# Rescheduling the attention maximum pass into the tail of the first FFN, and the handover from FFN to attention

A Trainium2 kernel in raw Bass, reviewed for correctness before it was run.

## The reference

~~~python
import numpy as np
import jax
import jax.numpy as jnp
def _softmax(x, axis=-1):
    return jax.nn.softmax(x, axis=axis)
def _gelu(x):
    return jax.nn.gelu(x, approximate=True)
def _silu(x):
    return jax.nn.silu(x)
def _sigmoid(x):
    return jax.nn.sigmoid(x)
def _layernorm(x, axis=-1, eps=1e-05):
    m = jnp.mean(x, axis=axis, keepdims=True)
    v = jnp.var(x, axis=axis, keepdims=True)
    return (x - m) / jnp.sqrt(v + eps)
def _scatter_add(tgt, idx, src, axis=0):
    return tgt.at[idx].add(src)
def _segment_sum(src, seg, n):
    return jax.ops.segment_sum(src, seg, n)
kernel_name = 'mk_macaron_d1_jaxref_r4_a49bb4'
def setup_inputs(seed: int=0):
    np.random.seed(seed)
    _w = jnp.asarray
    def _L0_attn_setup():
        import jax, jax.numpy as jnp
        import numpy as np
        B, T, D, H = (4, 512, 256, 16)
        HD = D // H
        EPS = 1e-05
        NEG = 10000000000.0
        key = jax.random.key(seed)
        k1, k2, k3 = jax.random.split(key, 3)
        return {'target': jax.random.normal(k1, (B, T, D), dtype=jnp.float32), 'w_qkv': jax.random.normal(k2, (D, 3 * D), dtype=jnp.float32) * 0.02, 'w_proj': jax.random.normal(k3, (D, D), dtype=jnp.float32) * (0.02 / np.sqrt(24.0)), 'b_proj': jnp.zeros((D,), dtype=jnp.float32), 'ln_gamma': jnp.ones((D,), dtype=jnp.float32), 'ln_beta': jnp.zeros((D,), dtype=jnp.float32)}
    _L0_attn_in = _L0_attn_setup()
    def _L0_ffn_setup():
        import jax, jax.numpy as jnp
        import numpy as np
        B, T, D_IN, D_OUT = (4, 512, 256, 256)
        N_EXPERTS, N_ACTIVE = (8, 2)
        key = jax.random.key(seed)
        k1, k2, k3, k4, k5 = jax.random.split(key, 5)
        s_in = 1.0 / np.sqrt(D_IN)
        x = jax.random.normal(k1, (B, T, D_IN), dtype=jnp.float32)
        w_router = jax.random.uniform(k2, (N_EXPERTS, D_IN), jnp.float32, -s_in, s_in)
        b_router = jax.random.uniform(k3, (N_EXPERTS,), jnp.float32, -s_in, s_in)
        w_experts = jax.random.uniform(k4, (N_EXPERTS, D_OUT, D_IN), jnp.float32, -s_in, s_in)
        b_experts = jax.random.uniform(k5, (N_EXPERTS, D_OUT), jnp.float32, -s_in, s_in)
        return {'x': x, 'w_router': w_router, 'b_router': b_router, 'w_experts': w_experts, 'b_experts': b_experts}
    _L0_ffn_in = _L0_ffn_setup()
    _d = {'L0_attn_target': _L0_attn_in['target'], 'L0_attn_w_qkv': _L0_attn_in['w_qkv'], 'L0_attn_w_proj': _L0_attn_in['w_proj'], 'L0_attn_b_proj': _L0_attn_in['b_proj'], 'L0_attn_ln_gamma': _L0_attn_in['ln_gamma'], 'L0_attn_ln_beta': _L0_attn_in['ln_beta'], 'L0_ffn_w_router': _L0_ffn_in['w_router'], 'L0_ffn_b_router': _L0_ffn_in['b_router'], 'L0_ffn_w_experts': _L0_ffn_in['w_experts'], 'L0_ffn_b_experts': _L0_ffn_in['b_experts']}
    _x0 = _d['L0_attn_target']
    _d['L0_attn_target'] = jax.random.normal(jax.random.fold_in(jax.random.key(seed), 1), (4, 1024, 256), dtype=_x0.dtype)
    del _x0
    return _d
def reference(L0_attn_target, L0_attn_w_qkv, L0_attn_w_proj, L0_attn_b_proj, L0_attn_ln_gamma, L0_attn_ln_beta, L0_ffn_w_router, L0_ffn_b_router, L0_ffn_w_experts, L0_ffn_b_experts):
    def _L0_attn_ref(target, w_qkv, w_proj, b_proj, ln_gamma, ln_beta):
        import jax, jax.numpy as jnp
        import numpy as np
        B, T, D, H = (4, 512, 256, 16)
        HD = D // H
        EPS = 1e-05
        NEG = 10000000000.0
        b, t, d = target.shape
        resid = target
        qkv = target @ w_qkv
        q, k, v = jnp.split(qkv, 3, axis=-1)
        q = q.reshape(b, t, H, HD).transpose(0, 2, 1, 3)
        k = k.reshape(b, t, H, HD).transpose(0, 2, 1, 3)
        v = v.reshape(b, t, H, HD).transpose(0, 2, 1, 3)
        scores = jnp.einsum('bhqd,bhkd->bhqk', q, k) * (1.0 / np.sqrt(HD))
        causal = (jnp.arange(t)[:, None] >= jnp.arange(t)[None, :]).astype(scores.dtype)
        scores = scores * causal - (1.0 - causal) * NEG
        attn = jax.nn.softmax(scores, axis=-1)
        out = jnp.einsum('bhqk,bhkd->bhqd', attn, v)
        out = out.transpose(0, 2, 1, 3).reshape(b, t, d)
        proj = out @ w_proj + b_proj
        x = proj + resid
        mu = jnp.mean(x, axis=-1, keepdims=True)
        var = jnp.var(x, axis=-1, keepdims=True)
        return (x - mu) * jax.lax.rsqrt(var + EPS) * ln_gamma + ln_beta
    def _L0_ffn_ref(x, w_router, b_router, w_experts, b_experts):
        import jax, jax.numpy as jnp
        import numpy as np
        B, T, D_IN, D_OUT = (4, 512, 256, 256)
        N_EXPERTS, N_ACTIVE = (8, 2)
        gamma = jax.nn.softmax(jnp.einsum('btd,ed->bte', x, w_router) + b_router, axis=-1)
        _, expert_ids = jax.lax.top_k(gamma, N_ACTIVE)
        mask = (expert_ids[..., None] == jnp.arange(N_EXPERTS)).any(axis=-2)
        y_all = jnp.einsum('btd,eod->bteo', x, w_experts) + b_experts
        y = jnp.einsum('bte,bteo->bto', mask.astype(x.dtype), y_all)
        return y
    x = L0_attn_target
    x = x + 0.5 * _L0_ffn_ref(_layernorm(x, axis=-1), L0_ffn_w_router, L0_ffn_b_router, L0_ffn_w_experts, L0_ffn_b_experts)
    x = x + _L0_attn_ref(_layernorm(x, axis=-1), L0_attn_w_qkv, L0_attn_w_proj, L0_attn_b_proj, L0_attn_ln_gamma, L0_attn_ln_beta)
    x = x + 0.5 * _L0_ffn_ref(_layernorm(x, axis=-1), L0_ffn_w_router, L0_ffn_b_router, L0_ffn_w_experts, L0_ffn_b_experts)
    return x
_drawn_inputs = setup_inputs
def setup_inputs(seed=0):
    import zlib
    import numpy as np
    out = dict(_drawn_inputs(seed))
    spreads = {'L0_attn_b_proj': (0.0, 0.1),
     'L0_attn_ln_gamma': (1.0, 0.2),
     'L0_attn_ln_beta': (0.0, 0.1)}
    factors = {'L0_attn_w_qkv': 8.0, 'L0_attn_w_proj': 8.0}
    for name, (base, spread) in spreads.items():
        noise = np.random.default_rng([zlib.crc32(name.encode()), seed]).standard_normal(out[name].shape)
        drawn = base * np.exp(spread * noise) if base else spread * noise
        out[name] = jnp.asarray(drawn.astype(out[name].dtype))
    for name, factor in factors.items():
        out[name] = (out[name] * factor).astype(out[name].dtype)
    return out
~~~

## The kernel before

This version passed the check below.

Parts that the change does not touch are left out, as marked.

~~~python
from contextlib import ExitStack
import concourse.bass as bass
import numpy as np
from concourse import mybir
F32 = mybir.dt.float32
F32R = mybir.dt.float32r
BF16 = mybir.dt.bfloat16
ALU = mybir.AluOpType
ACT = mybir.ActivationFunctionType
AX = mybir.AxisListType
ds = bass.ds
P = 128
BATCH, SEQ, D = 4, 1024, 256
TOK = BATCH * SEQ
NT = TOK // P
DK = D // P
NE = 8
HEADS, HD = 16, 16
CH = 512
TPC = CH // P
NCH = TOK // CH
EPS = 1e-5
GH = 4
HGS = HEADS // GH
NG = BATCH * HGS
KT = SEQ // P
SLOT = 32
SCALE = HD ** -0.5
MASKED = -1.0e30
ROWS = 6 * HD
MROWS = ROWS + 3
PARTS = ((0, 3), (3, 2), (5, 1))
EPIECES = NE * D // CH
WBANKS = 1 + EPIECES * DK
EARLY = {NCH - 4: range(1, 8), NCH - 3: range(1, 8), NCH - 2: range(8), NCH - 1: range(16)}
EARLY_FROM = {c: sum(len(EARLY[b]) for b in EARLY if b < c) for c in (*EARLY, NCH)}
FIRST = (39, 42, 47, 50)
CREDIT = 8
INVERT_AT = 30
MAXIMA = (3, 3, 2, 3, 5, 4, 4, 3, 4, 3, 4, 1)
FIRST_MAXIMA = (6, 3, 2, 3, 5, 4, 4, 3, 4, 3, 4, 1)
LAST_MAXIMA = (3, 3, 2, 2, 3, 3, 3, 3, 2, 1, 0, 0)
MAXIMUM_FIRST = (1, 1, 1, 1, 0, 0, 1, 1, 1, 0, 0, 1)
BEHIND = -2
PRODUCTS = ((0, 0), (1, 2), (3, 1), (6, 1), (8, 2), (8, 1), (0, 0), (7, 2), (8, 1), (0, 0), (2, 1), (0, 1))
def at(events):
    return max(events, 0) + CREDIT if isinstance(events, int) else events + CREDIT
class Group:
    def __init__(self, turn, u):
        self.turn, self.u = turn, u
# ... lines 51 to 57 left out
def build(nc, x, w_qkv, w_proj, b_proj, ln_gamma, ln_beta, w_router, b_router, w_experts, b_experts, out):
# ... lines 59 to 61 left out
    s.q_parts = nc.dram_tensor("q_parts", (3, D, TOK), BF16).ap()
    s.k_parts = nc.dram_tensor("k_parts", (3, D, TOK), BF16).ap()
    s.att_num = nc.dram_tensor("att_num", (D, TOK), F32).ap()
    s.att_rec = nc.dram_tensor("att_rec", (HEADS, TOK), F32).ap()
# ... lines 66 to 72 left out
    with ExitStack() as ctx:
        def sb(name, shape, dt=F32, scope=ctx):
            return scope.enter_context(nc.sbuf_tensor(name, shape, dt))
# ... lines 76 to 92 left out
        s.banks = [ctx.enter_context(nc.psum_tensor(f"bank{n}", [P, CH], F32)) for n in range(8)]
# ... lines 94 to 119 left out
def ffn(nc, s, ctx, a, first):
# ... lines 121 to 128 left out
    def sem(name):
        every.append(ctx.enter_context(nc.semaphore(f"{tag}_{name}")))
        return every[-1]
    q = Signals()
    if first:
        def once(name):
            return ctx.enter_context(nc.semaphore(name))
# ... lines 136 to 244 left out
    def inverse_std(act, m, mv_, log_, out_ln, n_ag, n_lg, n_rc):
        act.wait_ge(n_ag, at(m + 1))
        act.activation(log_[:], mv_[:, :, 1:2], ACT.Ln, bias=s.eps[:, 0:1]).then_inc(n_lg, 1)
        act.wait_ge(n_lg, at(m + 1))
        act.activation(out_ln[:, :, 0:1], log_[:], ACT.Exp, scale=-0.5).then_inc(n_rc, 1)
# ... lines 250 to 271 left out
    def ring_wait(pe, c, i):
        if i >= 4:
            pe.wait_ge(q.combined, at(32 * c + 2 * (i - 3) if exists(c) else 32 * NCH))
            if not exists(c):
                pe.wait_ge(q.qk_rest, at(4 * (c - 2) + (i - 16) + 1))
        else:
            pe.wait_ge(q.combined, at(32 * (c - 1) + 2 * (13 + i)))
            if first:
                pe.wait_ge(q.qk_rest, at(4 * (c - 2) + i + 1))
    def sync(sp):
        if first:
# ... lines 283 to 311 left out
        def store_parts(m):
            for j in range(4):
                dst = (s.q_parts, s.k_parts)[j // 2]
                sp.wait_ge(q.qk_lo, at(4 * m + j + 1))
                sp.dma_start(dst[:, (j % 2) * P:(j % 2 + 1) * P, ds(CH * m, CH)].rearrange("a p n -> p a n"),
                             part[j][:]).then_inc(q.stored[j], 16)
        def slot(c, par, nth):
            if first:
# ... lines 320 to 323 left out
                if isinstance(c, int) and c == NCH - 1:
                    sp.wait_ge(q.ffn_bank, at(16 * (NCH - 1)))
                    a.load_part(sp, Group(0, 1), True)
                    sp.wait_ge(q.ffn_bank, at(16 * NCH))
                    a.load_part(sp, Group(0, 1), False)
                    a.place_maxima(sp, Group(0, 0))
                if exists(c - 1):
                    store_parts(c - 1)
            else:
                if exists(c + 3):
                    load_attention(c + 3, 1 - par)
                if isinstance(c, int) and c == last_slot:
                    for t in range(TPC):
                        if t < TPC - 1:
                            sp.wait_ge(q.x_ready, at(TPC * c + t + 1))
                        else:
                            sp.wait_ge(q.closing, at(3))
                        sp.dma_start(s.out[:, row(c, t), :], s.xs[:, row(c, t), :]).then_inc(q.written, 16)
                else:
# ... lines 343 to 359 left out
        else:
            sp.wait_ge(q.written, at(16 * (NCH - 1 + TPC)))
    def gpsimd(pool):
        if first:
# ... lines 364 to 373 left out
        def clear_masks():
            for par in range(2):
                pool.memset(mask[par][:], 0.0).then_inc(q.mask_zero, 1)
        def add_tiles(c, which):
            for t in which:
                pool.wait_ge(q.combined, at(8 * (TPC * c + t) + 8))
                pool.sem_inc(q.apart, 1)
                pool.tensor_tensor(s.xs[:, row(c, t), :].rearrange("p a d -> p (a d)"), acc[t % 2][0][:],
                                   acc[t % 2][1][:], ALU.add).then_inc(q.x_ready, 1)
        def low_parts(m):
            for j in range(4):
                pool.wait_ge(q.qk_mid, at(4 * m + j + 1))
                pool.tensor_tensor(part[j][:, 2, :], rest[j % 2][:], part[j][:, 1, :],
                                   ALU.subtract).then_inc(q.qk_lo, 1)
        def add_bias(m):
            pool.wait_ge(q.resid_ready, at(m + 1))
            pool.wait_ge(q.xa_ready, at(2 * m))
            wide = s.bproj[:].unsqueeze(1).broadcast_to([P, TPC, D])
            pool.tensor_tensor(residb[:], resid[:], wide, ALU.add).then_inc(q.resid_bias, 1)
        def shift_x(m):
# ... lines 394 to 401 left out
            pool.wait_ge(q.scaled, at(m + 1))
            pool.wait_ge(q.x_shifted, at(m + 1))
            pool.sem_inc(q.apart, 1)
            pool.tensor_tensor(s.xs[:, tiles(m), :], yg[:], xb[:], ALU.add).then_inc(q.x2_ready, 1)
        def slot(c, par, nth):
            if first:
                if exists(c):
                    add_tiles(c, range(TPC))
                if isinstance(c, int) and c == NCH:
                    pool.wait_ge(q.qk_lo, at(4 * (NCH - 1)))
                    pool.wait_ge(q.ffn_bank, at(16 * NCH))
                    a.ones_keys(pool, 1, 3)
                    pool.wait_ge(q.v_bank, at(2 * NCH))
                    a.ones_keys(pool, 2, 4)
                    a.ones_values(pool, 1, 5)
                if exists(c - 1):
                    low_parts(c - 1)
                if isinstance(c, int) and c == 3:
                    a.ready_group0(pool)
            else:
                if exists(c + 2):
                    affine_add(c + 2)
                add_tiles(c, (0, 1))
                if exists(c + 3):
                    add_bias(c + 3)
                    shift_x(c + 3)
                add_tiles(c, (2,) if isinstance(c, int) and c == last_slot else (2, 3))
        if first:
            clear_masks()
# ... lines 431 to 446 left out
        if first:
            pool.wait_ge(q.qk_bank, at(4 * NCH))
    def scalar(act):
        def weights_hi(banks):
# ... lines 451 to 458 left out
        def split_hi(m, par):
            act.wait_ge(q.turned, at(m + 1))
            act.wait_ge(q.ffn_bank, at(16 * (m - 1)))
            for h in range(DK):
                act.activation(xt[par][0][:, h, :], pt[h][:], ACT.Copy).then_inc(q.hi_ready, 1)
        def logits_out(m):
            act.wait_ge(q.router_done, at(m + 1))
            act.wait_ge(q.logits_turned, at(m))
            act.activation(logits_t[:], pr[0:NE, :], ACT.Identity, bias=s.brouter[:, 0:1]).then_inc(q.logits_ready, 1)
        def mask_out(m, par):
            act.wait_ge(q.mask_turned, at(m + 1))
            act.wait_ge(q.bias_done, at(2 * (m - 1)))
            act.activation(mask_t[par][:], pr_b[:], ACT.Copy).then_inc(q.maskt_ready, 1)
        def bias_out(c, pair):
            act.wait_ge(q.bias_done, at(2 * c + pair + 1))
            act.wait_ge(q.combined, at(8 * (TPC * (c - 1) + 2 * pair + 2)))
            act.activation(ybias[pair][:].rearrange("p t d -> p (t d)"), pb[:], ACT.Copy).then_inc(q.bias_ready, 1)
        def spread(m):
            act.wait_ge(q.xh_ready, at(m))
# ... lines 478 to 483 left out
        def spread2(m):
            inverse_std(act, m, mv2, std2, s.ln2[:, tiles(m), :], q.aggr2, q.std2, q.rstd2)
        def norm2(m):
            act.wait_ge(q.norm2, at(m + 1))
            act.wait_ge(q.turned2, at(m))
            act.sem_inc(q.apart, 1)
            normalize(act, xh2, xs_tile(m), ln2_of(m), q.xh2_ready)
        def split2(m):
            act.wait_ge(q.turned2, at(m + 1))
            act.wait_ge(q.v_bank, at(2 * m))
# ... lines 494 to 498 left out
        def v_out(m):
            for pair in range(2):
                act.wait_ge(q.v_bank, at(2 * m + pair + 1))
                act.sem_inc(q.apart, 1)
                act.activation(s.v_all[:, ds(TPC * m + 2 * pair, 2), :], pt[pair][:].rearrange("p (t d) -> p t d", d=D),
                               ACT.Copy).then_inc(q.v_ready, 1)
        def qk_hi(m, j):
            act.wait_ge(q.qk_bank, at(4 * m + j + 1))
            act.wait_ge(q.stored[j], at(16 * m))
            act.activation(part[j][:, 0, :], ring[j][:], ACT.Copy).then_inc(q.qk_hi, 1)
        def qk_mid(m, j):
            act.wait_ge(q.qk_rest, at(4 * m + j + 1))
            act.activation(part[j][:, 1, :], rest[j % 2][:], ACT.Copy).then_inc(q.qk_mid, 1)
        def residual(m):
            act.wait_ge(q.resid_bias, at(m))
# ... lines 514 to 523 left out
        def slot(c, par, nth):
            if exists(c):
                bias_out(c, 0)
            if first and exists(c - 1) and exists(c):
                spread2(c - 1)
                norm2(c - 1)
            if not first and exists(c + 2):
                norm3(c + 2)
            if exists(c + 1):
# ... lines 533 to 536 left out
            if first and exists(c - 1) and exists(c):
                split2(c - 1)
            if not first and exists(c + 3):
                residual(c + 3)
            if exists(c + 2):
                spread(c + 2)
            if exists(c + 1):
                mask_out(c + 1, 1 - par)
            if exists(c + 2):
                norm(c + 2)
            if first and exists(c - 1):
                v_out(c - 1)
                closing = isinstance(c, int) and c == NCH - 1
                if closing:
                    spread2(c)
                for j in (0, 2):
                    if closing and j:
                        split2(c)
                    qk_hi(c - 1, j)
                    if closing and not j:
                        norm2(c)
                    qk_hi(c - 1, j + 1)
                    qk_mid(c - 1, j)
                    qk_mid(c - 1, j + 1)
        if first:
            nc.scalar.preload_act_table_set("natural_log_exp_and_others")
            act.dma_start(wr_in[:], s.w_router).then_inc(q.router_in, 16)
            act.dma_start(be_in[:], s.b_experts).then_inc(q.bias_in, 16)
            act.dma_start(s.brouter[:], s.b_router).then_inc(q.router_in, 16)
            act.dma_start(wqk_in, s.w_qk).then_inc(q.qk_in, 16)
            act.dma_start(wv_in, s.w_v).then_inc(q.v_in, 16)
            act.wait_ge(q.consts, 3)
            act.activation(unused[:], s.eps[:, 0:1], ACT.Exp)
# ... lines 570 to 606 left out
    def tensor(pe):
        def turn(m):
# ... lines 609 to 611 left out
            elif isinstance(m, int):
                pe.wait_ge(q.xa_ready, at(2 * min(m + 2, NCH)))
            else:
                pe.wait_ge(q.xa_ready, at(2 * (m + 2)))
            pe.wait_ge(q.lo_ready, at(2 * m))
            transpose_chunk(pt, xh).then_inc(q.turned, 1)
        def router(m, par):
            pe.wait_ge(q.lo_ready, at(2 * m + 2))
            pe.wait_ge(q.maskt_ready, at(m))
            if first and isinstance(m, int) and m - 1 in EARLY:
                pe.wait_ge(a.mread, at(EARLY_FROM[m]))
            pair_product(pr[0:NE, :], s.wr, slice(0, NE), xt[par], slice(0, CH), True).then_inc(q.router_done, 1)
        def turn_logits(m):
# ... lines 625 to 630 left out
        def turn_mask(m, par):
            pe.wait_ge(q.mask_ready, at(m + 1))
            nc.tensor.transpose(pr_b[:], mask[par][:].rearrange("p t e -> p (t e)"),
                                s.ident_b[:]).then_inc(q.mask_turned, 1)
        def bias(c, par, pair):
            pe.wait_ge(q.maskt_ready, at(c + 1))
            pe.wait_ge(q.bias_ready, at(2 * c + pair))
            for i in range(2):
                last = nc.tensor.matmul(pb[:, i * D:(i + 1) * D], mask_t[par][:], s.bias_rows[:, 2 * pair + i, :],
                                        start=True, stop=True)
            last.then_inc(q.bias_done, 1)
        def experts(c, par, t, which=range(4)):
            for n in which:
                ring_wait(pe, c, 4 * t + n)
                pair_product(ring[n][:], s.we, slice(n * CH, (n + 1) * CH), xt[par], slice(t * P, (t + 1) * P),
                             False).then_inc(q.ffn_bank, 1)
                if (t, n) == (TPC - 1, 2 if first else 3) and exists(c + 1):
                    turn_mask(c + 1, 1 - par)
                position = early_position(c, t, n)
                if position is not None:
                    if position == 0:
                        pe.wait_ge(a.consts, at(2))
                    if position == EARLY_FROM[c]:
                        pe.wait_ge(q.maskt_ready, at(c + 1))
                    a.first_scores(pe, position, position + 1)
        def turn2(m):
            pe.wait_ge(q.xh2_ready, at(m + 1))
            pe.wait_ge(q.lo_ready, at(2 * min(m + 3, NCH) if isinstance(m, int) else 2 * (m + 3)))
            pe.wait_ge(q.v_ready, at(2 * m))
            transpose_chunk(pt, xh2).then_inc(q.turned2, 1)
        def values(m):
            pe.wait_ge(q.lo2_ready, at(m + 1))
            for pair in range(2):
                for i in range(2):
                    t = 2 * pair + i
                    last = pair_product(pt[pair][:, i * D:(i + 1) * D], s.wv, slice(0, D), xt2r, slice(t * P, (t + 1) * P),
                                        False)
                last.then_inc(q.v_bank, 1)
        def queries_keys(m, c):
            pe.wait_ge(q.lo2_ready, at(m + 1))
            for j in range(4):
                ring_wait(pe, c, 16 + j)
                pair_product(ring[j][:], s.wqk, slice(j * P, (j + 1) * P), xt2r, slice(0, CH),
                             True).then_inc(q.qk_bank, 1)
        def project(m, par, pairs=(0, 1)):
            pe.wait_ge(q.att_ready, at(m + 1))
            pe.wait_ge(q.lo_ready, at(2 * (m - 1) if not isinstance(m, int) or m > 1 else 0))
            pe.wait_ge(q.xa_ready, at(2 * m))
            for pair in pairs:
                for i in range(2):
# ... lines 681 to 685 left out
        def slot(c, par, nth):
            if not first and exists(c + 2) and not (isinstance(c, int) and c == 0):
                project(c + 2, par)
            if first and isinstance(c, int) and c == 0:
                experts(0, 0, 0, (0, 1))
                turn_mask(0, 0)
                experts(0, 0, 0, (2,))
                pe.wait_ge(q.bias_placed, 16 * 3 * TPC)
                bias(0, 0, 0)
                experts(0, 0, 0, (3,))
                pe.wait_ge(q.wqk_lo, 2)
            elif exists(c):
                bias(c, par, 0)
                experts(c, par, 0)
            if exists(c + 1):
                turn(c + 1)
            if exists(c):
                experts(c, par, 1)
            if exists(c + 1):
                router(c + 1, 1 - par)
            if first and exists(c - 1):
                turn2(c - 1)
            if first and not exists(c):
                pe.wait_ge(q.bias_ready, at(2 * NCH))
                a.first_scores(pe, FIRST[0], FIRST[1])
            if exists(c):
                bias(c, par, 1)
                experts(c, par, 2)
            if exists(c + 1):
                turn_logits(c + 1)
            if exists(c):
                experts(c, par, 3)
            if first and exists(c - 1):
                values(c - 1)
                if isinstance(c, int) and c == NCH - 1:
                    a.first_scores(pe, FIRST[0] - 1, FIRST[0])
                if not exists(c):
                    a.first_scores(pe, FIRST[1], FIRST[2])
                queries_keys(c - 1, c)
        def turn_weights(banks):
            for k in banks:
                if k >= 4:
                    pe.wait_ge(q.w_lo, k - 3)
                if k == 0:
                    pe.wait_ge(q.router_in, 2 * 16)
                    for h in range(DK):
                        last = nc.tensor.transpose(ring[0][:, h * NE:(h + 1) * NE], wr_in[:, h * P:(h + 1) * P],
# ... lines 733 to 740 left out
        if first:
# ... lines 742 to 745 left out
            pe.wait_ge(q.w_lo, 1)
            router(0, 0)
            turn_logits(0)
            pe.wait_ge(q.w_lo, WBANKS)
        else:
            def lead(early, block):
                if (early, block) == (1, 10):
                    pe.wait_ge(a.mread, at(a.max_banks))
                    project(0, 0, (0,))
                if (early, block) == (1, 11):
# ... lines 756 to 762 left out
                if (early, block) == (0, 8):
                    router(0, 0)
                if (early, block) == (0, 10):
                    turn_logits(0)
            a.tensor(pe, lead)
            project(2, 0)
            turn_mask(0, 0)
            pe.wait_ge(a.expd, at(a.nexp * NG))
            pe.wait_ge(a.o_copied, at(2 * NG))
        slots(pe, slot)
        if first:
            pe.wait_ge(q.qk_rest, at(4 * (NCH - 1) + 1))
            a.first_scores(pe, FIRST[2], FIRST[3])
            pe.wait_ge(q.v_ready, at(2 * NCH))
            pe.wait_ge(q.qk_rest, at(4 * NCH))
    def vector(dve):
        def weights_lo(banks):
            for k in banks:
                dve.wait_ge(q.w_hi, k + 1)
                if k == 0:
                    src = ring[0][:, 0:DK * NE]
                    hi, lo = (w[:].rearrange("p k e -> p (k e)") for w in s.wr)
                else:
                    n, half = divmod(k - 1, DK)
# ... lines 787 to 798 left out
        def norm(m):
            if first and isinstance(m, int) and m <= 2:
                dve.wait_ge(q.x_in[m], 16)
                dve.sem_inc(q.apart, 1)
# ... lines 803 to 814 left out
        def split_lo(m, par):
            for h in range(DK):
                dve.wait_ge(q.hi_ready, at(2 * m + h + 1))
                dve.tensor_tensor(xt[par][1][:, h, :], pt[h][:], xt[par][0][:, h, :].bitcast(F32),
                                  ALU.subtract).then_inc(q.lo_ready, 1)
        def split2(m):
            dve.wait_ge(q.hi2_ready, at(m + 1))
            dve.wait_ge(q.qk_bank, at(4 * m))
# ... lines 823 to 847 left out
        def combine(c, par, t):
            done = 8 * (TPC * c + t)
            closes = not first and isinstance(c, int) and (c, t) == (last_slot, TPC - 1)
            for n in range(4):
                if closes and n == 3:
                    dve.wait_ge(q.combined, at(done + 6))
                    dve.tensor_tensor(total[:], acc[t % 2][0][:], acc[t % 2][1][:], ALU.add).then_inc(q.closing, 1)
                dve.wait_ge(q.ffn_bank, at(16 * c + 4 * t + n + 1))
                if n == 0:
                    dve.wait_ge(q.bias_ready, at(2 * c + t // 2 + 1))
                    dve.wait_ge(q.mask_ready, at(c + 1))
                    dve.wait_ge(q.x_ready, at(TPC * c + t - 1))
                for i in range(2):
                    dst = acc[t % 2][i]
                    if closes and n == 3:
                        dve.wait_ge(q.closing, at(i + 1))
                        last = s.xs[:, row(c, t), :].rearrange("p a d -> p (a d)")
                        dve.scalar_tensor_tensor(out=(dst[:], last)[i], in0=ring[n][:, i * D:(i + 1) * D],
                                                 scalar=mask[par][:, t, 2 * n + i:2 * n + i + 1],
                                                 in1=(total[:], acc[t % 2][0][:])[i],
                                                 op0=ALU.mult, op1=ALU.add).then_inc(q.closing, 1)
                        continue
                    if n:
# ... lines 871 to 878 left out
                if position is not None:
                    a.first_reads(dve, position, position + 1)
        def qk_rests(m, which=range(4)):
            for j in which:
                dve.wait_ge(q.qk_hi, at(4 * m + j + 1))
                dve.wait_ge(q.qk_lo, at(4 * m + j - 1))
                dve.tensor_tensor(rest[j % 2][:], ring[j][:], part[j][:, 0, :], ALU.subtract).then_inc(q.qk_rest, 1)
        def attended(m, par, nth):
            dve.wait_ge((q.num_loaded0, q.num_loaded1)[par], at(16 * 3 * (nth + 1)))
# ... lines 888 to 904 left out
        def slot(c, par, nth):
            if first and exists(c - 1) and exists(c):
                stats2(c - 1)
                scale2(c - 1)
            if not first and exists(c + 2):
                add_residual(c + 2)
                scale3(c + 2)
# ... lines 912 to 915 left out
            if exists(c):
                combine(c, par, 1)
            if not first and exists(c + 3):
                attended(c + 3, 1 - par, nth + 1 + par)
            if exists(c):
# ... lines 921 to 923 left out
            if first and exists(c - 1) and exists(c):
                split2(c - 1)
            if exists(c + 2):
                norm(c + 2)
                scale(c + 2)
            if exists(c):
                combine(c, par, 3)
            if first and isinstance(c, int) and c == NCH - 1:
                stats2(c)
                a.first_reads(dve, FIRST[0] - 1, FIRST[0])
                scale2(c)
                qk_rests(c - 1, (0, 1))
                a.first_reads(dve, FIRST[0], FIRST[1] - 1)
                split2(c)
                a.first_reads(dve, FIRST[1] - 1, FIRST[1])
                qk_rests(c - 1, (2, 3))
                a.first_reads(dve, FIRST[1], FIRST[2])
            elif first and exists(c - 1):
                qk_rests(c - 1)
            if first and not exists(c):
                a.first_reads(dve, FIRST[2], FIRST[3])
        if first:
            norm(0)
            bias_parts()
            scale(0)
            dve.wait_ge(q.consts, 5)
            dve.sem_inc(q.apart, 1)
            dve.tensor_copy(s.ident_b[:], s.ident[:]).then_inc(q.consts, 1)
            weights_lo(range(5))
            split_lo(0, 0)
# ... lines 954 to 1033 left out
def attention(nc, s, ctx):
# ... lines 1035 to 1051 left out
    def sem(name):
        every.append(ctx.enter_context(nc.semaphore(f"b_{name}")))
# ... lines 1054 to 1080 left out
    den_placed = [sem(f"den_placed{u}") for u in range(3)]
    mscore, mread = sem("mscore"), sem("mread")
    mfinal, mpart = sem("mfinal"), sem("mpart")
    escore, expd, kept, summed = sem("escore"), sem("expd"), sem("kept"), sem("summed")
# ... lines 1085 to 1090 left out
    def exists(g):
        return not isinstance(g.n, int) or 0 <= g.n < NG
    def lead_step(lead, g, block):
        if isinstance(g.n, int) and g.n >= NG - 2:
            lead(NG - 1 - g.n, block)
    def stream(g):
        rest = [(g + 1, n) for n in range(early, len(munits))] if exists(g + 1) else []
        new = [(g + 2, n) for n in range(early)] if exists(g + 2) else []
        turn = [(g + 1, None)] if exists(g + 1) else []
        return rest + new[:3] + turn + new[3:]
    first_stream = [(Group(0, 0), n) for n in range(len(munits))] + [(Group(0, 0), None)] + [(Group(0, 1), n) for n in range(early)]
    def place(g, n):
        return nmax + early + nmax * g.n + n, (early + n) % 3
    def placed(g):
        left = [(first_stream[n], n, first_bank(n)) for n in range(FIRST[3], len(first_stream))] if g.n == 0 else []
        return left + [(entry, *place(g, n)) for n, entry in enumerate(stream(g))]
    def exp_bank(g, unit):
        return (nexp * g.u + unit) % 3
    unit0 = [sum(len(u) for u in eunits[:b]) for b in range(nkb + 1)]
    sel_blocks = [b for b, (j, half, start, width) in enumerate(keys) if half * CH + start == j * P]
    def load_row(sp, g, part, a, queries):
        head, tok = (g.n % HGS) * (GH * HD), (g.n // HGS) * SEQ
        piece = PARTS[part][0] + a
        src = s.q_parts[part, ds(head, GH * HD), ds(tok, SEQ)] if queries else s.k_parts[a, ds(head, GH * HD), ds(tok, SEQ)]
# ... lines 1115 to 1129 left out
    def ones_values(pool, u, nth):
        pool.memset(vs[u][:, :, :, HD:SLOT], 1.0).then_inc(vones, 1)
        pool.wait_ge(vones, at(nth))
    def ones_keys(pool, u, nth):
        pool.memset(ks[u][ROWS:MROWS, :, :], 1.0).then_inc(vones, 1)
        pool.wait_ge(vones, at(nth))
    def ready_group0(pool):
# ... lines 1137 to 1143 left out
        copy_values(pool, Group(0, 0))
    def max_scores(pe, entry, position, bank):
        g, n = entry
        pe.wait_ge(mread, at(position - 2))
        if n is None:
            pe.wait_ge(mfinal, at(g.n + 1))
# ... lines 1150 to 1158 left out
        last.then_inc(mscore, 1)
    def max_read(dve, entry, position, bank):
        g, n = entry
        dve.wait_ge(mscore, at(position + 1))
        if n is None:
            t, r, m = turned, turned_rest, mparts[g.u]
            dve.tensor_copy(t[:], ms[bank][0:GH * KT, 0:P]).then_inc(mread, 1)
            dve.wait_ge(mread, at(position + 1))
            if not (isinstance(g.turn, int) and g.turn == 0):
                dve.wait_ge(mplaced[g.u], at(16 * 3 * g.turn))
# ... lines 1169 to 1176 left out
        i, lo, width, heads, diagonal = munits[n]
        dst = neg1[g.u][:, heads[0]:heads[0] + len(heads), i:i + 1] if lo == 0 else \
            neg2[g.u][:, heads[0]:heads[0] + len(heads), i - CH // P:i - CH // P + 1]
        if diagonal:
            for a in range(len(heads)):
                part = ms[bank][:, a * width:(a + 1) * width]
                last = dve.tensor_tensor_reduce(part, part, below[:, CH - width:CH], -1.0, 3.0e38, ALU.add, ALU.min,
                                                dst[:, a, :])
            last.then_inc(mread, 1)
        else:
            dve.tensor_reduce(dst, ms[bank][:, 0:len(heads) * width].rearrange("p (h w) -> p h w", w=width), AX.X,
                              ALU.max, negate=True).then_inc(mread, 1)
        if n == len(munits) - 1:
            dve.wait_ge(mread, at(position + 1))
            late = neg1[g.u][:, :, CH // P:KT]
            dve.tensor_tensor(late, late, neg2[g.u][:], ALU.min).then_inc(mfinal, 1)
    def first_bank(position):
        if position < FIRST[0]:
            return 0
        return (position - FIRST[0]) % 2 if position < FIRST[2] else position % 3
    def first_scores(pe, lo, hi):
        for position in range(lo, hi):
            if position <= FIRST[0]:
                pe.wait_ge(mread, at(position))
            elif position < FIRST[2]:
                pe.wait_ge(mread, at(position - 1))
            max_scores(pe, first_stream[position], position, first_bank(position))
    def first_reads(dve, lo, hi):
        for position in range(lo, hi):
            max_read(dve, first_stream[position], position, first_bank(position))
    def place_maxima(sp, g):
        sp.wait_ge(mpart, at(5 * g.n + 5))
        for part in range(3):
            sp.dma_start(qs[g.u][ROWS + part:ROWS + part + 1, :, :].rearrange("a c n -> a (c n)"),
                         mparts[g.u][:, part, :]).then_inc(mplaced[g.u], 16)
    def sync(sp, lead):
# ... lines 1213 to 1220 left out
        def store_inverse(g):
            tok = (g.n // HGS) * SEQ
            sp.wait_ge(inverted, at(g.n + 1))
            for c in range(GH):
                dst = s.att_rec[ds((g.n % HGS) * GH + c, 1), ds(tok, SEQ)].rearrange("a (p n) -> (a p) n", p=SLOT)
                sp.dma_start(dst, rcp[g.u][SLOT * c:SLOT * (c + 1), :]).then_inc(rec_stored[g.u], 16)
        for one in s.qk_stored:
            sp.wait_ge(one, at(16 * NCH))
        def slot(g):
            if exists(g + 2):
# ... lines 1231 to 1242 left out
        for u in range(3):
            sp.wait_ge(stored[u], at(16 * GH * len(range(u, NG, 3))))
            sp.wait_ge(rec_stored[u], at(16 * GH * len(range(u, NG, 3))))
    def gpsimd(pool, lead):
        def slot(g):
# ... lines 1248 to 1259 left out
    def scalar(act, lead):
        def copy_out(g, half):
            act.wait_ge(summed, at(nkb * g.n + (4 if half == 0 else nkb)))
            if exists(g + (-2)):
                old = g + (-2)
                act.wait_ge(stored[old.u], at(16 * GH * (old.turn + 1)))
                act.wait_ge(den_placed[old.u], at(16 * GH * (old.turn + 1)))
            act.activation(oev[g.n % 2][:, half * CH:(half + 1) * CH], os_[half][:], ACT.Copy).then_inc(o_copied, 1)
        def slot(g):
            for b, (j, half, start, width) in enumerate(keys):
                if (g.n, b) == (0, 2):
                    for one in s.qk_stored:
                        act.wait_ge(one, at(16 * NCH))
                for n, heads in enumerate(eunits[b]):
                    unit = unit0[b] + n
                    act.wait_ge(escore, at(nexp * g.n + unit + 1))
                    if n == 0:
                        act.wait_ge(summed, at(nkb * g.n + b - 3))
                    hp = len(heads)
                    act.activation(probs[b % 4][:, heads[0]:heads[0] + hp, 0:width],
                                   es[exp_bank(g, unit)][:, 0:hp * width].rearrange("p (h w) -> p h w", w=width),
                                   ACT.Exp, scale=SCALE).then_inc(expd, 1)
                if b == 1 and exists(g + (-1)):
                    copy_out(g + (-1), 1)
                if b == 5:
                    copy_out(g, 0)
                lead_step(lead, g, b)
        slots(slot)
        copy_out(Group(0, 0) + (NG - 1), 1)
    def tensor(pe, lead):
        def exp_unit(g, b, n):
            j, half, start, width = keys[b]
# ... lines 1292 to 1301 left out
        def products(g, b):
            j, half, start, width = keys[b]
            pe.wait_ge(expd, at(nexp * g.n + unit0[b + 1]))
            if b in sel_blocks:
                pe.wait_ge(kept, at(len(sel_blocks) * g.n + sel_blocks.index(b) + 1))
            if b == 0:
                pe.wait_ge(v_copied, at(g.n + 1))
            if j == 0:
                pe.wait_ge(o_copied, at(2 * g.n - 1 + half))
            for c in range(GH):
                last = nc.tensor.matmul(os_[half][SLOT * c:SLOT * (c + 1), start:CH], vs[g.n % 2][:, j, c, :],
                                        probs[b % 4][:, c, 0:width], start=(j == 0),
                                        stop=(j == (half + 1) * CH // P - 1))
            last.then_inc(summed, 1)
        pe.wait_ge(vones, at(5))
        def slot(g):
            lead_step(lead, g, -1)
            entries = placed(g)
            block = BEHIND
            for b in range(nkb):
                steps = paced(len(eunits[b]), (FIRST_MAXIMA if g.n == 0 else MAXIMA if exists(g + 2) else LAST_MAXIMA)[b], MAXIMUM_FIRST[b])
                here, count = PRODUCTS[b]
                unit = 0
                for n in range(len(steps) + 1):
                    if n == min(here, len(steps)):
                        for _ in range(count):
                            if block >= 0:
                                products(g, block)
                            elif exists(g + (-1)):
                                products(g + (-1), nkb + block)
                            block += 1
                    if n < len(steps) and not steps[n]:
                        exp_unit(g, b, unit)
                        unit += 1
# ... lines 1336 to 1367 left out
INPUTS = ("L0_attn_target", "L0_attn_w_qkv", "L0_attn_w_proj", "L0_attn_b_proj", "L0_attn_ln_gamma", "L0_attn_ln_beta",
          "L0_ffn_w_router", "L0_ffn_b_router", "L0_ffn_w_experts", "L0_ffn_b_experts")
def kernel(**inputs):
# ... lines 1371 to 1375 left out
    for name in INPUTS:
        a = np.ascontiguousarray(inputs[name])
        arrays[name] = a
        args.append(nc.dram_tensor(name, a.shape, mybir.dt.from_np(a.dtype), kind="ExternalInput").ap())
    out = nc.dram_tensor("out", (BATCH, SEQ, D), F32, kind="ExternalOutput").ap()
# ... lines 1381 to 1384 left out
~~~

## The change

The change lets the early maximum scores of attention alternate between two PSUM banks, the router bank and the bias bank, while the first FFN runs its last four chunks. It reorders the closing slots so that the last chunk's transpose, the query/key products and the first scores of group 1 overlap. The last two middle-part copies move into the exponentials of group 0, so PE can enter attention before the last two query/key banks have been read. The aim is fewer stalls between the two phases.

~~~diff
--- before.py
+++ after.py
@@ -31,15 +31,15 @@
 MROWS = ROWS + 3
 PARTS = ((0, 3), (3, 2), (5, 1))
 EPIECES = NE * D // CH
 WBANKS = 1 + EPIECES * DK
-EARLY = {NCH - 4: range(1, 8), NCH - 3: range(1, 8), NCH - 2: range(8), NCH - 1: range(16)}
+EARLY = {NCH - 4: range(8), NCH - 3: range(1, 8), NCH - 2: range(8), NCH - 1: (*range(8), *range(9, 16))}
 EARLY_FROM = {c: sum(len(EARLY[b]) for b in EARLY if b < c) for c in (*EARLY, NCH)}
-FIRST = (39, 42, 47, 50)
+FIRST = (38, 39, 40, 42, 47)
 CREDIT = 8
 INVERT_AT = 30
 MAXIMA = (3, 3, 2, 3, 5, 4, 4, 3, 4, 3, 4, 1)
-FIRST_MAXIMA = (6, 3, 2, 3, 5, 4, 4, 3, 4, 3, 4, 1)
+FIRST_MAXIMA = (6, 4, 3, 4, 6, 4, 4, 3, 4, 3, 3, 1)
 LAST_MAXIMA = (3, 3, 2, 2, 3, 3, 3, 3, 2, 1, 0, 0)
 MAXIMUM_FIRST = (1, 1, 1, 1, 0, 0, 1, 1, 1, 0, 0, 1)
 BEHIND = -2
 PRODUCTS = ((0, 0), (1, 2), (3, 1), (6, 1), (8, 2), (8, 1), (0, 0), (7, 2), (8, 1), (0, 0), (2, 1), (0, 1))
@@ -379,10 +379,10 @@
                 pool.wait_ge(q.combined, at(8 * (TPC * c + t) + 8))
                 pool.sem_inc(q.apart, 1)
                 pool.tensor_tensor(s.xs[:, row(c, t), :].rearrange("p a d -> p (a d)"), acc[t % 2][0][:],
                                    acc[t % 2][1][:], ALU.add).then_inc(q.x_ready, 1)
-        def low_parts(m):
-            for j in range(4):
+        def low_parts(m, which=range(4)):
+            for j in which:
                 pool.wait_ge(q.qk_mid, at(4 * m + j + 1))
                 pool.tensor_tensor(part[j][:, 2, :], rest[j % 2][:], part[j][:, 1, :],
                                    ALU.subtract).then_inc(q.qk_lo, 1)
         def add_bias(m):
@@ -407,15 +407,17 @@
             if first:
                 if exists(c):
                     add_tiles(c, range(TPC))
                 if isinstance(c, int) and c == NCH:
-                    pool.wait_ge(q.qk_lo, at(4 * (NCH - 1)))
-                    pool.wait_ge(q.ffn_bank, at(16 * NCH))
-                    a.ones_keys(pool, 1, 3)
                     pool.wait_ge(q.v_bank, at(2 * NCH))
                     a.ones_keys(pool, 2, 4)
                     a.ones_values(pool, 1, 5)
-                if exists(c - 1):
+                if isinstance(c, int) and c == NCH - 1:
+                    low_parts(c - 1, (0, 1))
+                    pool.wait_ge(q.ffn_bank, at(16 * NCH))
+                    a.ones_keys(pool, 1, 3)
+                    low_parts(c - 1, (2, 3))
+                elif exists(c - 1):
                     low_parts(c - 1)
                 if isinstance(c, int) and c == 3:
                     a.ready_group0(pool)
             else:
@@ -545,20 +547,34 @@
             if exists(c + 2):
                 norm(c + 2)
             if first and exists(c - 1):
                 v_out(c - 1)
-                closing = isinstance(c, int) and c == NCH - 1
-                if closing:
+                if isinstance(c, int) and c == NCH - 1:
                     spread2(c)
-                for j in (0, 2):
-                    if closing and j:
-                        split2(c)
-                    qk_hi(c - 1, j)
-                    if closing and not j:
-                        norm2(c)
-                    qk_hi(c - 1, j + 1)
-                    qk_mid(c - 1, j)
-                    qk_mid(c - 1, j + 1)
+                    qk_hi(c - 1, 0)
+                    norm2(c)
+                    qk_hi(c - 1, 1)
+                    qk_mid(c - 1, 0)
+                    split2(c)
+                    qk_mid(c - 1, 1)
+                    qk_hi(c - 1, 2)
+                    qk_hi(c - 1, 3)
+                    qk_mid(c - 1, 2)
+                    qk_mid(c - 1, 3)
+                elif exists(c):
+                    for j in (0, 2):
+                        qk_hi(c - 1, j)
+                        qk_hi(c - 1, j + 1)
+                        qk_mid(c - 1, j)
+                        qk_mid(c - 1, j + 1)
+                else:
+                    qk_hi(c - 1, 0)
+                    qk_hi(c - 1, 1)
+                    qk_mid(c - 1, 0)
+                    qk_mid(c - 1, 1)
+                    qk_hi(c - 1, 2)
+                    qk_hi(c - 1, 3)
+                    s.last_mid = lambda j: qk_mid(NCH - 1, j)
         if first:
             nc.scalar.preload_act_table_set("natural_log_exp_and_others")
             act.dma_start(wr_in[:], s.w_router).then_inc(q.router_in, 16)
             act.dma_start(be_in[:], s.b_experts).then_inc(q.bias_in, 16)
@@ -651,8 +667,11 @@
                     if position == 0:
                         pe.wait_ge(a.consts, at(2))
                     if position == EARLY_FROM[c]:
                         pe.wait_ge(q.maskt_ready, at(c + 1))
+                        pe.wait_ge(q.bias_ready, at(2 * c + 1))
+                    if (t, n) == (2, 1):
+                        pe.wait_ge(q.bias_ready, at(2 * c + 2))
                     a.first_scores(pe, position, position + 1)
         def turn2(m):
             pe.wait_ge(q.xh2_ready, at(m + 1))
             pe.wait_ge(q.lo_ready, at(2 * min(m + 3, NCH) if isinstance(m, int) else 2 * (m + 3)))
@@ -665,11 +684,11 @@
                     t = 2 * pair + i
                     last = pair_product(pt[pair][:, i * D:(i + 1) * D], s.wv, slice(0, D), xt2r, slice(t * P, (t + 1) * P),
                                         False)
                 last.then_inc(q.v_bank, 1)
-        def queries_keys(m, c):
+        def queries_keys(m, c, which=range(4)):
             pe.wait_ge(q.lo2_ready, at(m + 1))
-            for j in range(4):
+            for j in which:
                 ring_wait(pe, c, 16 + j)
                 pair_product(ring[j][:], s.wqk, slice(j * P, (j + 1) * P), xt2r, slice(0, CH),
                              True).then_inc(q.qk_bank, 1)
         def project(m, par, pairs=(0, 1)):
@@ -700,28 +719,40 @@
             if exists(c + 1):
                 turn(c + 1)
             if exists(c):
                 experts(c, par, 1)
-            if exists(c + 1):
+            spread_units = first and isinstance(c, int) and c in EARLY
+            if exists(c + 1) and not spread_units:
                 router(c + 1, 1 - par)
-            if first and exists(c - 1):
+            if first and exists(c - 1) and exists(c):
                 turn2(c - 1)
-            if first and not exists(c):
-                pe.wait_ge(q.bias_ready, at(2 * NCH))
-                a.first_scores(pe, FIRST[0], FIRST[1])
-            if exists(c):
+            if spread_units:
+                experts(c, par, 2, (0,))
+                pe.wait_ge(a.mread, at(EARLY_FROM[c] + sum(n < 8 for n in EARLY[c])))
+                bias(c, par, 1)
+                if exists(c + 1):
+                    router(c + 1, 1 - par)
+                experts(c, par, 2, (1, 2, 3))
+            elif exists(c):
                 bias(c, par, 1)
                 experts(c, par, 2)
             if exists(c + 1):
                 turn_logits(c + 1)
             if exists(c):
                 experts(c, par, 3)
-            if first and exists(c - 1):
+            if first and isinstance(c, int) and c == NCH - 1:
                 values(c - 1)
-                if isinstance(c, int) and c == NCH - 1:
-                    a.first_scores(pe, FIRST[0] - 1, FIRST[0])
+                a.first_scores(pe, FIRST[0], FIRST[1])
+                queries_keys(c - 1, c, (0, 1))
+                a.first_scores(pe, FIRST[1], FIRST[2])
+                queries_keys(c - 1, c, (2,))
+                turn2(c)
+                queries_keys(c - 1, c, (3,))
+                a.first_scores(pe, FIRST[2], FIRST[3])
+            elif first and exists(c - 1):
+                values(c - 1)
                 if not exists(c):
-                    a.first_scores(pe, FIRST[1], FIRST[2])
+                    a.first_scores(pe, FIRST[3], FIRST[4])
                 queries_keys(c - 1, c)
         def turn_weights(banks):
             for k in banks:
                 if k >= 4:
@@ -770,12 +801,11 @@
             pe.wait_ge(a.expd, at(a.nexp * NG))
             pe.wait_ge(a.o_copied, at(2 * NG))
         slots(pe, slot)
         if first:
-            pe.wait_ge(q.qk_rest, at(4 * (NCH - 1) + 1))
-            a.first_scores(pe, FIRST[2], FIRST[3])
             pe.wait_ge(q.v_ready, at(2 * NCH))
-            pe.wait_ge(q.qk_rest, at(4 * NCH))
+            pe.wait_ge(q.qk_rest, at(4 * (NCH - 1) + 2))
+            s.qk_rest = q.qk_rest
     def vector(dve):
         def weights_lo(banks):
             for k in banks:
                 dve.wait_ge(q.w_hi, k + 1)
@@ -929,20 +959,19 @@
             if exists(c):
                 combine(c, par, 3)
             if first and isinstance(c, int) and c == NCH - 1:
                 stats2(c)
-                a.first_reads(dve, FIRST[0] - 1, FIRST[0])
+                a.first_reads(dve, FIRST[0], FIRST[1])
                 scale2(c)
-                qk_rests(c - 1, (0, 1))
-                a.first_reads(dve, FIRST[0], FIRST[1] - 1)
+                qk_rests(c - 1, (0,))
+                a.first_reads(dve, FIRST[1], FIRST[2])
+                qk_rests(c - 1, (1,))
                 split2(c)
-                a.first_reads(dve, FIRST[1] - 1, FIRST[1])
+                a.first_reads(dve, FIRST[2], FIRST[3])
                 qk_rests(c - 1, (2, 3))
-                a.first_reads(dve, FIRST[1], FIRST[2])
+                a.first_reads(dve, FIRST[3], FIRST[4])
             elif first and exists(c - 1):
                 qk_rests(c - 1)
-            if first and not exists(c):
-                a.first_reads(dve, FIRST[2], FIRST[3])
         if first:
             norm(0)
             bias_parts()
             scale(0)
@@ -1101,9 +1130,9 @@
     first_stream = [(Group(0, 0), n) for n in range(len(munits))] + [(Group(0, 0), None)] + [(Group(0, 1), n) for n in range(early)]
     def place(g, n):
         return nmax + early + nmax * g.n + n, (early + n) % 3
     def placed(g):
-        left = [(first_stream[n], n, first_bank(n)) for n in range(FIRST[3], len(first_stream))] if g.n == 0 else []
+        left = [(first_stream[n], n, first_bank(n)) for n in range(FIRST[-1], len(first_stream))] if g.n == 0 else []
         return left + [(entry, *place(g, n)) for n, entry in enumerate(stream(g))]
     def exp_bank(g, unit):
         return (nexp * g.u + unit) % 3
     unit0 = [sum(len(u) for u in eunits[:b]) for b in range(nkb + 1)]
@@ -1190,17 +1219,12 @@
             dve.wait_ge(mread, at(position + 1))
             late = neg1[g.u][:, :, CH // P:KT]
             dve.tensor_tensor(late, late, neg2[g.u][:], ALU.min).then_inc(mfinal, 1)
     def first_bank(position):
-        if position < FIRST[0]:
-            return 0
-        return (position - FIRST[0]) % 2 if position < FIRST[2] else position % 3
+        return (position + 1) % 2 if position < FIRST[-1] else position % 3
     def first_scores(pe, lo, hi):
         for position in range(lo, hi):
-            if position <= FIRST[0]:
-                pe.wait_ge(mread, at(position))
-            elif position < FIRST[2]:
-                pe.wait_ge(mread, at(position - 1))
+            pe.wait_ge(mread, at(position - 1))
             max_scores(pe, first_stream[position], position, first_bank(position))
     def first_reads(dve, lo, hi):
         for position in range(lo, hi):
             max_read(dve, first_stream[position], position, first_bank(position))
@@ -1266,10 +1290,10 @@
                 act.wait_ge(den_placed[old.u], at(16 * GH * (old.turn + 1)))
             act.activation(oev[g.n % 2][:, half * CH:(half + 1) * CH], os_[half][:], ACT.Copy).then_inc(o_copied, 1)
         def slot(g):
             for b, (j, half, start, width) in enumerate(keys):
-                if (g.n, b) == (0, 2):
-                    for one in s.qk_stored:
+                if g.n == 0 and b in (2, 3):
+                    for one in s.qk_stored[2 * b - 4:2 * b - 2]:
                         act.wait_ge(one, at(16 * NCH))
                 for n, heads in enumerate(eunits[b]):
                     unit = unit0[b] + n
                     act.wait_ge(escore, at(nexp * g.n + unit + 1))
@@ -1278,8 +1302,10 @@
                     hp = len(heads)
                     act.activation(probs[b % 4][:, heads[0]:heads[0] + hp, 0:width],
                                    es[exp_bank(g, unit)][:, 0:hp * width].rearrange("p (h w) -> p h w", w=width),
                                    ACT.Exp, scale=SCALE).then_inc(expd, 1)
+                    if (g.n, b) == (0, 0) and n % 2:
+                        s.last_mid(2 + n // 2)
                 if b == 1 and exists(g + (-1)):
                     copy_out(g + (-1), 1)
                 if b == 5:
                     copy_out(g, 0)
@@ -1307,8 +1333,10 @@
             if b == 0:
                 pe.wait_ge(v_copied, at(g.n + 1))
             if j == 0:
                 pe.wait_ge(o_copied, at(2 * g.n - 1 + half))
+            if (g.n, b) == (0, 0):
+                pe.wait_ge(s.qk_rest, at(4 * NCH))
             for c in range(GH):
                 last = nc.tensor.matmul(os_[half][SLOT * c:SLOT * (c + 1), start:CH], vs[g.n % 2][:, j, c, :],
                                         probs[b % 4][:, c, 0:width], start=(j == 0),
                                         stop=(j == (half + 1) * CH // P - 1))
~~~

## The check

The check is the build for the chip, then a run in the instruction-level simulator with its race detector on. The run must end, and the outputs must be finite and agree with the reference within bounds. The ways it can end:

A. it passes
B. a data race: two accesses to the same memory (SBUF, PSUM or DRAM) that nothing orders, a PSUM bank conflict among them
C. a semaphore race: a wait that different increments can meet, or an increment or clear that is not ordered with a wait and can change what the wait sees
D. deadlock or hang: instructions wait on each other for ever, whether the build finds the cycle, the simulator stops, or the run times out
E. NaN or inf turns up in an output or on the way
F. wrong values: finite, but they differ from the reference by more than the check allows
G. a read of memory that was never written or still holds another tile's data, or an access out of bounds
H. the build refuses the kernel: no space, an operand or instruction that the hardware rules do not allow, or a check of the builder such as low-precision accumulation
I. the chip stops the program with an error

## The review, before the run

Bank roles are inferred from the old waits. `ms[0]` is the router bank `pr`, `ms[1]` the bias bank `pb`, and `ms[2]` is `ring[0]`. The new waits fit `es` on `ring[1]` and the two `pt` banks, with `os_` on `ring[2]` and `ring[3]`.

**Position counts.** NCH is 8, so EARLY gives 8+7+8+15 = 38 and EARLY_FROM is 0, 8, 15, 23, 38. There are 38 maximum units, so position 38 is the transpose entry. The first stream has 53 entries. From 47 on, 6 are left, plus 39 makes 45, and the new FIRST_MAXIMA sums to 45. `early_position` is not shown. It must index EARLY[7] as a tuple with a gap; `.index` would do.

**`pb` shared with scores.** The first score of each early chunk waits for `q.bias_ready, at(2 * c + 1)`, so ACT has copied pair 0. `bias(c, par, 1)` follows a wait for `mread` at 8, 15, 23 and 31, which are the ends of the first-half positions. In chunk 7, unit 8 carries no score. Unit 9 waits for `bias_ready` 16 before position 31, and position 32 is the next to use `pb`. Safe.

**`pr` shared with scores.** `maskt_ready` guards entry and the same `mread` wait precedes `router(c + 1, 1 - par)`. Safe.

**Bank rotation.** With two banks, `mread >= position - 1` covers position-2. At the change to three banks, 47 takes bank 2, 48 takes bank 0 (last 45, needs 46 reads), and 49 takes bank 1 (last 46, needs 47). `max_scores` waits for position-2, which gives exactly those counts.

**Closing slot, cycles.**
- DVE read 38 needs PE score 38, which needs `mfinal` from read 37.
- `scale2(7)` feeds `norm2(7)`, then `turn2(7)`; PE has already issued products 0 to 2 by then.
- Score 39 needs the group 1 keys, which SP loads after `ffn_bank` 128.
- `qk_rests(6, 3)` needs `qk_lo` 26, which follows `qk_mid` 26 and `qk_rest` 26. No cycle.

**Deferred middle parts.** `last_mid(2)` follows exp unit 1 and waits for `qk_rest` 31; `last_mid(3)` follows unit 3 and waits for 32. DVE needs only `qk_lo` 29 and 30, fed by copies made before attention. Pool sets `vones` 5 before `low_parts(7)`, so PE can start. Block 0 has four one-head units, so both calls are emitted.

**Handover banks.** `qk_rest` 30 frees `ring[0]` and `ring[1]`, and `v_ready` 16 frees `pt`. The first product waits for `s.qk_rest, at(4 * NCH)` before writing `os_`. Safe under the inferred mapping.

**Stores against `probs`.** ACT waits for stores 0 and 1 at block 2, and 2 and 3 at block 3. This holds if `probs[2]` overlays only the first two parts; the allocation is not shown.

**`ones_keys(pool, 1, 3)`.** SP already loads the same `ks[1]` columns after `ffn_bank` 128 alone, so dropping the `qk_lo` wait looks harmless.

**Least trusted: the transposed operand `xt2r`.** `turn2(7)` now runs before `queries_keys(c - 1, c, (3,))`, which still reads chunk 6's `xt2r`. Previously `turned2` reaching 8 implied that all of chunk 6's products were done, through PE order. Now it implies only three of them, so `qk_bank` may be 27. DVE's `split2` is covered by `dve.wait_ge(q.qk_bank, at(4 * m))`, which is 28. ACT's `split2` shows `turned2` and `v_bank, at(2 * m)`, and the next five lines are hidden. Without a `qk_bank` wait there, ACT overwrites the high half under the last product: a certain race. The explicit `v_bank` wait, redundant in the old order, and the matching DVE wait suggest that readers are listed explicitly, so the wait is probably there. It would cause no deadlock, since neither product 3 nor `turn2(7)` before it needs ACT's `split2(7)`.

**Numerics.** The arithmetic and operands are unchanged; only order and banks move.

Chances: A 0.61, B 0.24, C 0.02, D 0.06, E 0.01, F 0.02, G 0.01, H 0.02, I 0.01.

Forecast: A

## The result

The version failed with a data race.

~~~text
RaceCondition: Serialization hazard (Pool instruction with Q7 core 6 writing SBUF partitions 96-111 then Pool instruction with Q7 core 0 writing SBUF partitions 96-111): the earlier instruction is Pool instruction #76 and engine Pool is only synchronized with Pool instructions through #74 when the current instruction issues; two Q7 cores both reading, or both writing, the same 16 SBUF partitions at the same time can corrupt data and hang the Pool engine (seen on trn2 hardware). Make the Pool engine wait for the earlier instruction's completion before it issues the current one.
Earlier instruction:
I-1187 :  PL TensorTensor wait:S[a_qk_mid]>=34 out=[dt.bfloat16@a_part1_117_set+1024:[[1536, 128], [1, 512]]] in=[dt.float32@a_rest1_121_set:[[512, 128], [1, 512]], dt.bfloat16@a_part1_117_set+512:[[1536, 128], [1, 512]]] op=AluOpType.subtract  update:S[a_qk_lo]++1
Current instruction:
I-1189 :  PL Memset wait:S[a_ffn_bank]>=136 out=[dt.bfloat16@b_ks1_50_set+393216:[[4096, 3], [1, 4096]]] mode=Const constant=16256  update:S[b_vones]++1
~~~

## The repair

A later version passed the same check. Against the failing version:

~~~diff
--- before.py
+++ after.py
@@ -402,23 +402,25 @@
             pool.wait_ge(q.scaled, at(m + 1))
             pool.wait_ge(q.x_shifted, at(m + 1))
             pool.sem_inc(q.apart, 1)
             pool.tensor_tensor(s.xs[:, tiles(m), :], yg[:], xb[:], ALU.add).then_inc(q.x2_ready, 1)
         def slot(c, par, nth):
             if first:
                 if exists(c):
                     add_tiles(c, range(TPC))
                 if isinstance(c, int) and c == NCH:
+                    pool.wait_ge(q.qk_lo, at(4 * (NCH - 1)))
                     pool.wait_ge(q.v_bank, at(2 * NCH))
                     a.ones_keys(pool, 2, 4)
                     a.ones_values(pool, 1, 5)
                 if isinstance(c, int) and c == NCH - 1:
                     low_parts(c - 1, (0, 1))
+                    pool.wait_ge(q.qk_lo, at(4 * (c - 1) + 2))
                     pool.wait_ge(q.ffn_bank, at(16 * NCH))
                     a.ones_keys(pool, 1, 3)
                     low_parts(c - 1, (2, 3))
                 elif exists(c - 1):
                     low_parts(c - 1)
                 if isinstance(c, int) and c == 3:
                     a.ready_group0(pool)
             else:
                 if exists(c + 2):
~~~

## Which parts matter

Each of these was run through the same check:

- only the part of the repair at lines 411 to 411 (from `pool.wait_ge(q.v_bank, at(2 * NCH))`) of the failing version: failed with a data race, as before
- only the part of the repair at lines 416 to 416 (from `pool.wait_ge(q.ffn_bank, at(16 * NCH))`) of the failing version: failed with a data race, as before

## Why

The fault is a hazard between two consecutive Pool instructions. They write different tensors on the same partitions, and they use different Q7 cores.

`ones_keys` runs `pool.memset(ks[u][ROWS:MROWS, :, :], 1.0)`. ROWS is 6 * 16 = 96 and MROWS is 99. The message shows the same thing: offset 393216 with row step 4096 is partition 96, count 3. It also says that core 0 does this write, although partitions 96-111 lie in core 6's share of a full-width instruction. The memset starts at partition 96, and by the message its work does not fall on the core that served those partitions in the 128-partition instruction before it.

The earlier instruction waits for `a_qk_mid` >= 34. Less the credit of 8 that is 26 = 4 * 6 + 1 + 1, so it is the piece j = 1 of chunk 6, issued by `low_parts(c - 1, (0, 1))` in slot c = 7. Core 6 writes partitions 96-111 of `part[1]`. The memset of `ks[1]` follows, and only `pool.wait_ge(q.ffn_bank, at(16 * NCH))` (136) stands between them.

That wait says nothing about Pool's low parts of chunk 6, and it has already been met. `low_parts` of chunk 6 needs `qk_mid`, hence `qk_rest`, `qk_hi` and the products of `queries_keys`, which PE issues after the last experts of chunk 7. So core 0 may start the memset while core 6 is still writing. The checker reports exactly this: Pool instruction #76 is outstanding, and Pool is synchronized only through #74.

The old code was safe because `pool.wait_ge(q.qk_lo, at(4 * (NCH - 1)))` came before the first memset. Apart from the credit, the printed code increments `qk_lo` only in Pool's own `low_parts`. Ahead of that wait in slot 8 the last full-width Pool work is the low parts of chunk 6, since `add_tiles` is skipped there, and they bring the count to 28. The wait was therefore a drain of Pool. The change deleted it and moved `ones_keys(pool, 1, 3)` into the middle of `low_parts`.

The deletion opened a second site. In slot 8, `ones_keys(pool, 2, 4)` now follows `low_parts(c - 1, (2, 3))` of slot 7 with only `q.v_bank` between them. `values(7)` depends on `split2(7)`, which DVE issues before `qk_rests(c - 1, (2, 3))`. So `v_bank` 16 does not imply that those low parts are done.

The repair adds one wait at each site. `at(4 * (c - 1) + 2)` with c = 7 is 26 plus credit: 24 increments from chunks 0 to 5 and the two just issued. `at(4 * (NCH - 1))` is 28 plus credit, which covers pieces 2 and 3 of chunk 6. Both wait for completion of the writing instructions, so they cure the fault and do not merely silence the check.

The runs of the parts show that both are needed, since either one alone still fails with a data race. With the line at 411 alone, the printed pair stays unordered. With the line at 416 alone, the remaining race is most likely the second site, but that run's message is not shown.

The other direction was already ordered, because `ones_keys` ends with `pool.wait_ge(vones, at(nth))`. The bank rotation, the FIRST and EARLY tables, the deferred middle parts and the split store waits are untouched by the repair.

The evidence does not settle which instructions are #74 and #75, or by which wait Pool was synchronized through #74.

## On a chip

It could do harm: the tool message says that two Q7 cores writing the same 16 partitions at the same time can corrupt data and hang the Pool engine, and that this was seen on trn2 hardware. The Trainium skill's "GPSIMD Engine Reference" supports the mechanism, since a core starts the next Pool instruction as soon as its own share is done, but it records only stale reads, and it gives partitions 96-111 of every instruction to core 6, so that core 0 writes them here rests on the tool message alone. Whether this kernel's timing would hit the overlap is not run.

## The review in hindsight

The step that went wrong is "SP already loads the same `ks[1]` columns after `ffn_bank` 128 alone, so dropping the `qk_lo` wait looks harmless." It assumed that the wait protected the bytes of `ks[1]` and checked only other users of that tensor.

The printed code shows another purpose. Apart from the credit, `qk_lo` is raised there only by Pool's `low_parts`, so Pool waiting on it is Pool waiting for itself. The memset starts at ROWS = 96 and covers three partitions, while `low_parts` covers 128. `ones_keys` also waits for its own memset with `pool.wait_ge(vones, at(nth))`, a sign that Pool program order was not relied on. The second site, `ones_keys(pool, 2, 4)` behind only `v_bank`, was not examined.

The 0.24 on B rested mainly on `xt2r`, called least trusted. The repaired version passes without touching it, so the review's guess that the hidden ACT lines guard it is consistent with the run.

## What to carry to other kernels

When a change removes or moves a wait by Pool on a semaphore that only Pool raises, treat that wait as a possible drain of the Pool engine and ask which instruction it separated from which. Compare the start partitions of neighbouring Pool instructions: by the tool message here, a short one starting at partition 96 can run on core 0 and overlap a full-width one still running on core 6, even when the tensors differ. A wait on another engine's progress orders nothing between two Pool instructions unless that progress depends on the first one's completion. Check every site the old wait covered, since here two needed a replacement.
